# Slot tables of a mixture-of-experts kernel built in two phases instead of three, with the table work rescheduled between the expert steps

A Trainium2 kernel in raw Bass, reviewed for correctness before it was run.

## The reference

~~~python
import numpy as np
import jax
import jax.numpy as jnp
def _softmax(x, axis=-1):
    return jax.nn.softmax(x, axis=axis)
def _gelu(x):
    return jax.nn.gelu(x, approximate=True)
def _silu(x):
    return jax.nn.silu(x)
def _sigmoid(x):
    return jax.nn.sigmoid(x)
def _layernorm(x, axis=-1, eps=1e-05):
    m = jnp.mean(x, axis=axis, keepdims=True)
    v = jnp.var(x, axis=axis, keepdims=True)
    return (x - m) / jnp.sqrt(v + eps)
def _scatter_add(tgt, idx, src, axis=0):
    return tgt.at[idx].add(src)
def _segment_sum(src, seg, n):
    return jax.ops.segment_sum(src, seg, n)
kernel_name = 'mk_metaformer_d1_conv_nchw256_r4_a75ec5'
def setup_inputs(seed: int=0):
    np.random.seed(seed)
    _w = jnp.asarray
    def _rec_inputs():
        import jax
        import jax.numpy as jnp
        _gk = jax.random.key(seed)
        x = 7.22e-05 + 1 * jax.random.normal(jax.random.fold_in(_gk, 1), (8, 64, 16, 16), jnp.float32)
        return x
    x = _rec_inputs()
    def _L0_conv_setup():
        import jax, jax.numpy as jnp
        import numpy as np
        key = jax.random.key(seed)
        ks = jax.random.split(key, 7)
        B, C, H, W = (8, 64, 16, 16)
        Ck, Cv, Co = (32, 32, 64)
        s = lambda fan_in: 1.0 / np.sqrt(fan_in)
        return {'x': jax.random.normal(ks[0], (B, C, H, W), dtype=jnp.float32), 'w_kq': jax.random.normal(ks[1], (Ck, C), dtype=jnp.float32) * s(C), 'b_kq': jax.random.normal(ks[2], (Ck,), dtype=jnp.float32) * s(C), 'w_v': jax.random.normal(ks[3], (Cv, C), dtype=jnp.float32) * s(C), 'b_v': jax.random.normal(ks[4], (Cv,), dtype=jnp.float32) * s(C), 'w_o': jax.random.normal(ks[5], (Co, Cv), dtype=jnp.float32) * s(Cv), 'b_o': jax.random.normal(ks[6], (Co,), dtype=jnp.float32) * s(Cv)}
    _L0_conv_all = _L0_conv_setup()
    _L0_conv_in = {k: v for k, v in _L0_conv_all.items() if k in ('w_kq', 'b_kq', 'w_v', 'b_v', 'w_o', 'b_o')}
    del _L0_conv_all
    def _L0_ffn_setup():
        import jax, jax.numpy as jnp
        import numpy as np
        N_EXPERTS = 8
        TOP_K = 2
        key = jax.random.key(seed)
        ks = jax.random.split(key, 5)
        B, T, C, E, H = (8, 512, 64, 8, 682)
        scale = 1.0 / np.sqrt(C)
        return {'x': jax.random.normal(ks[0], (B, T, C), dtype=jnp.float32), 'router_w': jax.random.normal(ks[1], (E, C), dtype=jnp.float32) * scale, 'w1': jax.random.normal(ks[2], (E, H, C), dtype=jnp.float32) * scale, 'w2': jax.random.normal(ks[3], (E, C, H), dtype=jnp.float32) * (1.0 / np.sqrt(H)), 'w3': jax.random.normal(ks[4], (E, H, C), dtype=jnp.float32) * scale}
    _L0_ffn_all = _L0_ffn_setup()
    _L0_ffn_in = {k: v for k, v in _L0_ffn_all.items() if k in ('router_w', 'w1', 'w2', 'w3')}
    del _L0_ffn_all
    return {'x': x, 'L0_conv_w_kq': _L0_conv_in['w_kq'], 'L0_conv_b_kq': _L0_conv_in['b_kq'], 'L0_conv_w_v': _L0_conv_in['w_v'], 'L0_conv_b_v': _L0_conv_in['b_v'], 'L0_conv_w_o': _L0_conv_in['w_o'], 'L0_conv_b_o': _L0_conv_in['b_o'], 'L0_ffn_router_w': _L0_ffn_in['router_w'], 'L0_ffn_w1': _L0_ffn_in['w1'], 'L0_ffn_w2': _L0_ffn_in['w2'], 'L0_ffn_w3': _L0_ffn_in['w3']}
def reference(x, L0_conv_w_kq, L0_conv_b_kq, L0_conv_w_v, L0_conv_b_v, L0_conv_w_o, L0_conv_b_o, L0_ffn_router_w, L0_ffn_w1, L0_ffn_w2, L0_ffn_w3):
    import jax
    import jax.numpy as jnp
    def _L0_conv_ref(x, w_kq, b_kq, w_v, b_v, w_o, b_o):
        import jax, jax.numpy as jnp
        import numpy as np
        B, C, H, W = x.shape
        N = H * W
        xf = x.reshape(B, C, N)
        kq = jnp.einsum('kc,bcn->bkn', w_kq, xf) + b_kq[None, :, None]
        v = jnp.einsum('vc,bcn->bvn', w_v, xf) + b_v[None, :, None]
        sim = jnp.einsum('bkn,bkm->bnm', kq, kq)
        attn = jax.nn.softmax(sim, axis=-1)
        ctx = jnp.einsum('bnm,bvm->bvn', attn, v)
        out = jnp.einsum('ov,bvn->bon', w_o, ctx) + b_o[None, :, None]
        return out.reshape(B, -1, H, W)
    def _L0_ffn_ref(x, router_w, w1, w2, w3):
        import jax, jax.numpy as jnp
        import numpy as np
        N_EXPERTS = 8
        TOP_K = 2
        B, T, C = x.shape
        flat = x.reshape(-1, C)
        logits = flat @ router_w.T
        probs = jax.nn.softmax(logits, axis=-1)
        topk_probs, topk_idx = jax.lax.top_k(probs, TOP_K)
        topk_probs = topk_probs / (jnp.sum(topk_probs, axis=-1, keepdims=True) + 1e-09)
        onehot = jax.nn.one_hot(topk_idx, N_EXPERTS, dtype=flat.dtype)
        gates = jnp.einsum('nk,nke->ne', topk_probs, onehot)
        h1 = jnp.einsum('nc,ehc->neh', flat, w1)
        h3 = jnp.einsum('nc,ehc->neh', flat, w3)
        h = jax.nn.silu(h1) * h3
        y = jnp.einsum('neh,ech->nec', h, w2)
        out = jnp.einsum('ne,nec->nc', gates, y)
        return out.reshape(B, T, C)
    def _gn(v, G=32, eps=1e-05):
        B_, C_, H_, W_ = v.shape
        g = v.reshape(B_, G, C_ // G, H_, W_)
        m = jnp.mean(g, axis=(2, 3, 4), keepdims=True)
        s = jnp.var(g, axis=(2, 3, 4), keepdims=True)
        return ((g - m) / jnp.sqrt(s + eps)).reshape(v.shape)
    def _ln_c(v, eps=1e-06):
        m = jnp.mean(v, axis=1, keepdims=True)
        s = jnp.var(v, axis=1, keepdims=True)
        return (v - m) / jnp.sqrt(s + eps)
    def _ln_t(v, eps=1e-05):
        m = jnp.mean(v, axis=-1, keepdims=True)
        s = jnp.var(v, axis=-1, keepdims=True)
        return (v - m) / jnp.sqrt(s + eps)
    def _to_tokens(v):
        B_, C_, H_, W_ = v.shape
        return v.reshape(B_, C_, H_ * W_).transpose(0, 2, 1)
    def _from_tokens(t, like):
        B_, C_, H_, W_ = like.shape
        return t.transpose(0, 2, 1).reshape(B_, C_, H_, W_)
    x = x + _L0_conv_ref(_ln_c(x), L0_conv_w_kq, L0_conv_b_kq, L0_conv_w_v, L0_conv_b_v, L0_conv_w_o, L0_conv_b_o)
    t = _to_tokens(x)
    t = t + _L0_ffn_ref(_ln_t(t), L0_ffn_router_w, L0_ffn_w1, L0_ffn_w2, L0_ffn_w3)
    x = _from_tokens(t, x)
    return x
_drawn_inputs = setup_inputs
def setup_inputs(seed=0):
    import zlib
    import numpy as np
    out = dict(_drawn_inputs(seed))
    spreads = {}
    factors = {'L0_conv_b_kq': 4.796}
    for name, (base, spread) in spreads.items():
        noise = np.random.default_rng([zlib.crc32(name.encode()), seed]).standard_normal(out[name].shape)
        drawn = base * np.exp(spread * noise) if base else spread * noise
        out[name] = jnp.asarray(drawn.astype(out[name].dtype))
    for name, factor in factors.items():
        out[name] = (out[name] * factor).astype(out[name].dtype)
    return out
~~~

## The kernel before

This version passed the check below.

Parts that the change does not touch are left out, as marked.

~~~python
from contextlib import ExitStack
import concourse.bass as bass
from concourse import mybir
F32 = mybir.dt.float32
F32R = mybir.dt.float32r
BF16 = mybir.dt.bfloat16
I32 = mybir.dt.int32
U32 = mybir.dt.uint32
ALU = mybir.AluOpType
ACT = mybir.ActivationFunctionType
AX = mybir.AxisListType
B, C, N = 8, 64, 256
CK = 32
E, H = 8, 682
K_TOP = 2
P = 128
TILES = B * N // P
BLK = 512
NBLK = B * N // BLK
TPB = BLK // P
BPB = BLK // N
EPS = (1e-6, 1e-5)
SUB = P
HALVES = 2
PAIR = HALVES * SUB
CAP = B * N
NS = E + (K_TOP * CAP - 1) // SUB
NT = -(-NS // HALVES)
MOST = CAP // SUB
KNOWN = (2, 3, NBLK)
PHASES = len(KNOWN)
OPENED = (0, 8, 16, NS)
assert all(OPENED[p + 1] <= -(-(K_TOP * BLK * KNOWN[p] - E * (SUB - 1)) // SUB) for p in range(PHASES - 1))
RW = C + 2
ID, GATE = C, C + 1
CHUNKS = -(-H // P)
HP = CHUNKS * P
WW = HP + CHUNKS * C
STEPS = CHUNKS // 2
PARK = K_TOP * CAP
YROWS = PARK + NS * SUB
WSLOTS = 8
XRING = 8
RING = 4
HRING = 2 * STEPS
def metaformer(nc, x_tok, projections, value_output, b_o, experts, xs, ys, out):
    with ExitStack() as ctx:
        def sb(name, shape, dt=F32):
            return ctx.enter_context(nc.sbuf_tensor(name, shape, dt))
        def sem(name):
            return ctx.enter_context(nc.semaphore(name))
        bank = [ctx.enter_context(nc.psum_tensor(f"bank{i}", [P, BLK], F32)) for i in range(8)]
        ident = sb("ident", [P, P])
        neg_half = sb("neg_half", [P, TILES])
        ones_row = sb("ones_row", [1, P])
        before = sb("before", [P, P], BF16)
        ones = sb("ones", [P, P], BF16)
        order = sb("order", [P, E])
        base = sb("base", [P, E])
        steps_sub = sb("steps_sub", [P, MOST])
        upto = sb("upto", [P, E, E])
        slot_at = sb("slot_at", [P, NS])
        slot_no = sb("slot_no", [P, 1])
        y_row = sb("y_row", [P, NS], I32)
        weights = sb("weights", [P, WSLOTS, WW])
        proj = sb("proj", [P, CK + E + 1])
        wk = sb("wk", [P, P // CK, CK], F32R)
        vo = sb("vo", [CK, 3 * C + 1])
        bo = sb("bo", [1, C])
        wu = sb("wu", [P, C], F32R)
        x_sb = sb("x_sb", [P, TILES, C])
        x_bias = sb("x_bias", [P, TILES, C])
        t_sb = sb("t_sb", [P, TILES, C])
        xn = sb("xn", [P, TILES, 2, C])
        rows = sb("rows", [P, TILES, K_TOP, RW])
        parts = sb("parts", [P, 2, TILES, 6])
        moments = sb("moments", [P, 2, TILES, 2])
        variance = sb("variance", [P, 2, TILES])
        rstd = sb("rstd", [P, 2, TILES])
        x_hi = sb("x_hi", [P, NBLK, BLK], F32R)
        x_lo = sb("x_lo", [P, NBLK, BLK], F32R)
        t_cols = sb("t_cols", [C, 2, BLK])
        u_sb = sb("u_sb", [P, TILES, C + 1])
        neg_max = sb("neg_max", [P, B, 2])
        bias = sb("bias", [P, C])
        inv_sum = sb("inv_sum", [P, B, 2])
        probs = sb("probs", [P, 2, 2, N])
        probsT = sb("probsT", [P, 2, 2, N])
        kq_left = sb("kq_left", [P, 2, BLK], F32R)
        kq_right = sb("kq_right", [P, 2, BLK], F32R)
        sorted8 = sb("sorted8", [P, TILES, E])
        index8 = sb("index8", [P, TPB, E], U32)
        chosen = sb("chosen", [P, TILES, K_TOP, E])
        taken = sb("taken", [P, NBLK, TPB, E], BF16)
        in_block = sb("in_block", [P, E])
        carry = sb("carry", [P, NBLK + 1, E], BF16)
        place = sb("place", [P, TPB, K_TOP, E])
        pos = sb("pos", [P, NBLK, TPB * K_TOP], I32)
        shift = sb("shift", [P, TILES, E])
        expo = sb("expo", [P, TILES, E])
        total = sb("total", [P, TILES])
        share = sb("share", [P, TILES])
        taken_by = sb("taken_by", [P, PHASES, E])
        over = sb("over", [P, E, MOST])
        full = sb("full", [P, E])
        upto_full = sb("upto_full", [P, E, E])
        ends = sb("ends", [P, E])
        given = sb("given", [P, E])
        used = sb("used", [P, PHASES, E])
        begin = sb("begin", [P, E])
        left = sb("left", [P, E])
        passed = sb("passed", [P, NS, E - 1])
        starts = sb("starts", [P, NS, E - 1])
        owner = sb("owner", [P, NS])
        first = sb("first", [P, NS])
        of_owner = sb("of_owner", [P, NS, E])
        starts_e = sb("starts_e", [P, NS, E])
        owned = sb("owned", [P, NS])
        row_at = sb("row_at", [P, NS])
        limit = sb("limit", [P, NS])
        table = sb("table", [P, 2, NS], I32)
        keep = sb("keep", [P, NS], I32)
        zeros = sb("zeros", [P, E * CAP * RW // (NBLK * P)])
        x_in = sb("x_in", [P, XRING, HALVES, RW])
        x_pairs = sb("x_pairs", [P, 2, HALVES, 2, C])
        x_cols = sb("x_cols", [P, 2, PAIR])
        act_sb = sb("act_sb", [P, 3, BLK])
        hid = sb("hid", [P, HRING, BLK])
        y_cols = sb("y_cols", [P, 2, P])
        y_out = sb("y_out", [P, RING, HALVES, C])
        y_in = sb("y_in", [P, TILES, K_TOP, C])
        total_y = sb("total_y", [P, TILES, C])
        result = sb("result", [P, B, P])
        wv, wo = vo[:, 0:2 * C], vo[:, 2 * C:3 * C]
        bk, bv = proj[:, CK + E:], vo[:, 3 * C:]
        x_loaded = [sem("x_loaded_first"), sem("x_loaded_rest")]
        consts_loaded = sem("consts_loaded")
        consts_made, ident_zeroed = sem("consts_made"), sem("ident_zeroed")
        ones_made, tables_made = sem("ones_made"), sem("tables_made")
        dve_step = sem("dve_step")
        dve_consts = sem("dve_consts")
        moments_ready = sem("moments_ready")
        variance_ready = sem("variance_ready")
        rstd_ready = sem("rstd_ready")
        xn_ready = sem("xn_ready")
        xT_done, x_hi_ready, x_lo_ready = sem("xT_done"), sem("x_hi_ready"), sem("x_lo_ready")
        kq_done, kq_hi_ready, kq_lo_ready = sem("kq_done"), sem("kq_hi_ready"), sem("kq_lo_ready")
        kq_stacked = [sem("kq_stacked_act"), sem("kq_stacked_dve")]
        u_done, u_copied = sem("u_done"), sem("u_copied")
        wu_done, bias_done, bias_added = sem("wu_done"), sem("bias_done"), sem("bias_added")
        bias_copied = sem("bias_copied")
        sim_done = sem("sim_done")
        max_ready = sem("max_ready")
        probs_ready = sem("probs_ready")
        probsT_done = sem("probsT_done")
        probsT_copied = [sem("probsT_copied_dve"), sem("probsT_copied_act")]
        attn_done = sem("attn_done")
        sum_inverted = sem("sum_inverted")
        t_ready = sem("t_ready")
        tn_ready = sem("tn_ready")
        tnT_done = sem("tnT_done")
        t_cols_ready = sem("t_cols_ready")
        logits_done, logits_read = sem("logits_done"), sem("logits_read")
        taken_ready, carry_ready = sem("taken_ready"), sem("carry_ready")
        rank_done, rank_read = sem("rank_done"), sem("rank_read")
        pos_ready, gates_ready = sem("pos_ready"), sem("gates_ready")
        shifted, exponents = sem("shifted"), sem("exponents")
        zeros_made, xs_cleared = sem("zeros_made"), sem("xs_cleared")
        dispatched = [sem(f"dispatched{p}") for p in range(PHASES)]
        counted, counts_ready = sem("counted"), sem("counts_ready")
        keep_ready, table_ready = sem("keep_ready"), sem("table_ready")
        w_loaded = [sem(f"w_loaded{i}") for i in range(WSLOTS)]
        x_in_loaded = [sem(f"x_in_loaded{i}") for i in range(XRING)]
        x_paired, y_row_ready = sem("x_paired"), sem("y_row_ready")
        x_turned, x_cols_ready = sem("x_turned"), sem("x_cols_ready")
        h1_done, h3_done = sem("h1_done"), sem("h3_done")
        silu_done, hid_done, hid_used = sem("silu_done"), sem("hid_done"), sem("hid_used")
        y_copied, y_turned, gated = sem("y_copied"), sem("y_turned"), sem("gated")
        y_scattered = [sem(f"y_scattered{i}") for i in range(RING)]
        y_loaded = [sem(f"y_loaded{q}") for q in range(NBLK)]
        pair_added, summed = sem("pair_added"), sem("summed")
        result_turned, result_ready = sem("result_turned"), sem("result_ready")
        stored = sem("stored")
        S_BANK, PT_BANK, O_BANK, U_BANK = bank[0:2], bank[2:4], bank[4], bank[5]
        T_BANK, K_BANK = bank[6], bank[7]
        H1_BANK, H3_BANK, Y_BANK, X_BANK, R_BANK = bank[0:2], bank[2:5], bank[5], bank[6], bank[7]
        CONST_DMAS = 3
        TABLES = 9 + PHASES
        PER_TILE = 16 * HALVES
        def halves(i):
            return range(min(HALVES, NS - HALVES * i))
        def live(i, columns):
            n = len(halves(i))
            return columns.rearrange("p (c q) -> p c q", q=PAIR)[:, :, 0:n * SUB]
        def tiles(k):
            return slice(TPB * k, TPB * (k + 1))
        def phase_of(k):
            return next(p for p in range(PHASES) if k < KNOWN[p])
        def pairs_of(p):
            return range(-(-OPENED[p] // HALVES), -(-OPENED[p + 1] // HALVES))
        block = ctx.enter_context(nc.Block())
        @block.sync
        def _(sp):
            own = (tiles(0), slice(TPB, TILES))
            sp.dma_start(x_sb[:, own[0], :], x_tok[:, own[0], :]).then_inc(x_loaded[0], 16)
            sp.dma_start(proj[:], projections).then_inc(consts_loaded, 16)
            sp.dma_start(vo[:], value_output).then_inc(consts_loaded, 16)
# ... lines 208 to 220 left out
            for p in range(PHASES):
                blocks = KNOWN[p] - (KNOWN[p - 1] if p else 0)
                sp.wait_ge(table_ready, p + 1)
                for i in pairs_of(p):
# ... lines 225 to 250 left out
        def _(pool):
# ... lines 252 to 296 left out
            for p in range(PHASES):
                count_up(slot_at[:, OPENED[p]:OPENED[p + 1]], [[SUB, OPENED[p + 1] - OPENED[p]]], 0, 0)
            count_up(slot_no[:], [[1, 1]], 0, 1)
            count_up(y_row[:], [[SUB, NS]], PARK, 1)
            nc.gpsimd.affine_select(out=upto[:], in_=upto[:], compare_op=ALU.is_ge, fill=0.0, base=0,
                                    pattern=[[1, E], [-1, E]], channel_multiplier=0).then_inc(tables_made, 1)
# ... lines 303 to 420 left out
        def _(dve):
# ... lines 422 to 525 left out
            def positions(k):
                dve.wait_ge(rank_done, k + 1)
                rank = K_BANK[:, 0:TPB * E].rearrange("p (t e) -> p t e", e=E)
                for p in range(PHASES - 1):
                    if KNOWN[p] == k:
                        count(p, K_BANK[:, TPB * E:(TPB + 1) * E])
                nc.vector.tensor_tensor(place[:], chosen[:, tiles(k), :, :],
                                        rank.unsqueeze(2).to_broadcast([P, TPB, K_TOP, E]),
                                        ALU.mult).then_inc(rank_read, 1)
                dve.wait_ge(rank_read, k + 1)
                with nc.allow_low_precision(reason="row numbers: whole and below 2^24"):
                    nc.vector.tensor_reduce(pos[:, k, :].rearrange("p (t c) -> p t c", c=K_TOP), place[:], AX.X,
                                            ALU.add).then_inc(pos_ready, 1)
            def count(p, sums):
                nc.vector.tensor_tensor(taken_by[:, p, :], sums, base[:], ALU.subtract).then_inc(counts_ready, 1)
            def subtiles_of_experts(p):
                dve.wait_ge(counts_ready, p + 1)
                last = p == PHASES - 1
                dims = [P, E, MOST]
                chain(nc.vector.scalar_tensor_tensor(out=over[:], in0=taken_by[:, p, :].unsqueeze(2).to_broadcast(dims),
                                                     scalar=float(SUB - 1) if last else 0.0,
                                                     in1=steps_sub[:].unsqueeze(1).to_broadcast(dims),
                                                     op0=ALU.add, op1=ALU.is_ge))
                chain(nc.vector.tensor_reduce(full[:], over[:], AX.X, ALU.add))
                if p > 0:
                    chain(nc.vector.tensor_tensor(full[:], full[:], used[:, p - 1, :], ALU.subtract))
                chain(nc.vector.tensor_tensor(upto_full[:], upto[:], full[:].unsqueeze(1).to_broadcast([P, E, E]),
                                              ALU.mult))
                chain(nc.vector.tensor_reduce(ends[:], upto_full[:], AX.X, ALU.add))
            def owners_of_slots(p):
                own = slice(OPENED[p], OPENED[p + 1])
                n = OPENED[p + 1] - OPENED[p]
                chain(nc.vector.tensor_scalar(given[:], ends[:], float(SUB), None, ALU.mult))
                end = given[:, 0:E - 1].unsqueeze(1).to_broadcast([P, n, E - 1])
                chain(nc.vector.tensor_tensor(passed[:, own, :], slot_at[:, own].unsqueeze(2).to_broadcast([P, n, E - 1]),
                                              end, ALU.is_ge))
                chain(nc.vector.tensor_reduce(owner[:, own], passed[:, own, :], AX.X, ALU.add))
                nc.vector.tensor_copy(table[:, 0, own], owner[:, own]).then_inc(dve_step, 1)
                steps[0] += 1
                chain(nc.vector.tensor_tensor(starts[:, own, :], passed[:, own, :], end, ALU.mult))
                chain(nc.vector.tensor_reduce(first[:, own], starts[:, own, :], AX.X, ALU.max))
                chain(nc.vector.tensor_tensor(row_at[:, own], slot_at[:, own], first[:, own], ALU.subtract))
            def rows_of_slots(p):
                own = slice(OPENED[p], OPENED[p + 1])
                n = OPENED[p + 1] - OPENED[p]
                all_e = [P, n, E]
                if p == 0:
                    nc.vector.scalar_tensor_tensor(out=table[:, 1, own], in0=owner[:, own], scalar=float(CAP),
                                                   in1=row_at[:, own], op0=ALU.mult, op1=ALU.add).then_inc(table_ready, 1)
                    return
                chain(nc.vector.scalar_tensor_tensor(out=begin[:], in0=used[:, p - 1, :], scalar=float(SUB), in1=base[:],
                                                     op0=ALU.mult, op1=ALU.add))
                chain(nc.vector.tensor_tensor(of_owner[:, own, :], order[:].unsqueeze(1).to_broadcast(all_e),
                                              owner[:, own].unsqueeze(2).to_broadcast(all_e), ALU.is_equal))
                chain(nc.vector.tensor_tensor(starts_e[:, own, :], of_owner[:, own, :],
                                              begin[:].unsqueeze(1).to_broadcast(all_e), ALU.mult))
                chain(nc.vector.tensor_reduce(owned[:, own], starts_e[:, own, :], AX.X, ALU.add))
                chain(nc.vector.tensor_tensor(owned[:, own], owned[:, own], row_at[:, own], ALU.add))
                nc.vector.tensor_scalar(table[:, 1, own], owned[:, own], float(E * CAP - SUB), None, ALU.min
                                        ).then_inc(table_ready, 1)
            def used_up(p):
                chain(nc.vector.tensor_scalar(given[:], ends[:], float(OPENED[p + 1] - OPENED[p]), None, ALU.min))
                before_ = slice(0, E - 1)
                if p == 0:
                    chain(nc.vector.tensor_copy(used[:, p, :], given[:]))
                else:
                    chain(nc.vector.tensor_tensor(used[:, p, :], used[:, p - 1, :], given[:], ALU.add))
                chain(nc.vector.tensor_tensor(used[:, p, 1:], used[:, p, 1:], given[:, before_], ALU.subtract))
            def occupancy(p):
                own = slice(OPENED[p], OPENED[p + 1])
                n = OPENED[p + 1] - OPENED[p]
                all_e = [P, n, E]
                chain(nc.vector.scalar_tensor_tensor(out=left[:], in0=used[:, p - 1, :], scalar=-float(SUB),
                                                     in1=taken_by[:, p, :], op0=ALU.mult, op1=ALU.add))
                chain(nc.vector.tensor_tensor(of_owner[:, own, :], of_owner[:, own, :],
                                              left[:].unsqueeze(1).to_broadcast(all_e), ALU.mult))
                chain(nc.vector.tensor_reduce(owned[:, own], of_owner[:, own, :], AX.X, ALU.add))
                chain(nc.vector.tensor_tensor(limit[:, own], owned[:, own], row_at[:, own], ALU.subtract))
                nc.vector.tensor_tensor(keep[:, own], limit[:, own], slot_no[:].to_broadcast([P, n]), ALU.is_gt
                                        ).then_inc(keep_ready, 1)
            nc.vector.memset(ones_row[:], 1.0).then_inc(dve_consts, 1)
            nc.vector.memset(u_sb[:, :, C:C + 1], 1.0).then_inc(dve_consts, 1)
            dve.wait_ge(x_loaded[0], 16)
            statistics(0, 0, x_sb)
            dve.wait_ge(consts_loaded, 16 * CONST_DMAS)
            whole = proj[:, 0:CK].unsqueeze(1).to_broadcast([P, P // CK, CK])
            chain(nc.vector.tensor_copy(wk[:], whole))
            nc.vector.tensor_tensor(wk[C:P], whole[C:P], wk[C:P].bitcast(F32), ALU.subtract).then_inc(dve_consts, 1)
            normalise_x(0)
            dve.wait_ge(wu_done, 1)
            chain(nc.vector.tensor_copy(wu[:], bank[0][:, 0:C]))
            nc.vector.tensor_tensor(wu[C:P, :], bank[0][C:P, 0:C], wu[C:P, :].bitcast(F32),
                                    ALU.subtract).then_inc(dve_consts, 1)
            dve.wait_ge(bias_done, 1)
            nc.vector.tensor_copy(bias[:], bank[1][:, 0:C]).then_inc(bias_copied, 1)
            x_low(0)
            dve.wait_ge(x_loaded[1], 16)
            statistics(0, 1, x_sb)
            kq_low(0)
            normalise_x(1)
            row_max(0)
            row_max(1)
            x_low(1)
            probsT_copy(0)
            statistics(0, 2, x_sb)
            kq_low(1)
            statistics(0, 3, x_sb)
            for k in range(NBLK):
                if k >= 1:
                    probsT_copy(BPB * k)
                if k + 1 < NBLK:
                    row_max(BPB * (k + 1))
                    row_max(BPB * (k + 1) + 1)
                if k == 0:
                    normalise_x(2)
                if k >= 1:
                    normalise_t(k - 1)
                if k + 2 < NBLK:
                    x_low(k + 2)
                residual(BPB * k)
                residual(BPB * k + 1)
                t_statistics(k)
                if k + 2 < NBLK:
                    kq_low(k + 2)
                if k + 3 < NBLK:
                    normalise_x(k + 3)
                if k >= 2:
                    weigh(k - 2)
                    positions(k - 2)
                if 1 <= k < NBLK - 1:
                    choose(k - 1)
            normalise_t(NBLK - 1)
            choose(NBLK - 2)
            weigh(NBLK - 2)
            positions(NBLK - 2)
            subtiles_of_experts(0)
            owners_of_slots(0)
            rows_of_slots(0)
            choose(NBLK - 1)
            weigh(NBLK - 1)
            positions(NBLK - 1)
            dve.wait_ge(counted, 1)
            count(PHASES - 1, U_BANK[:, 0:E])
            def pair_up(i):
                slot, n = i % XRING, len(halves(i))
                dve.wait_ge(x_in_loaded[slot], PER_TILE * (i // XRING) + 16 * n)
                if i >= 2:
                    dve.wait_ge(x_turned, i - 1)
                nc.vector.tensor_copy(x_pairs[:, i % 2, 0:n, :, :], x_in[:, slot, 0:n, 0:C].unsqueeze(2)
                                      .to_broadcast([P, n, 2, C])).then_inc(x_paired, 1)
                own = slice(HALVES * i, HALVES * i + n)
                ids = x_in[:, slot, 0:n, ID].bitcast(I32)
                if own.stop <= OPENED[PHASES - 1]:
                    nc.vector.tensor_copy(y_row[:, own], ids).then_inc(y_row_ready, 1)
                else:
                    dve.wait_ge(keep_ready, 1)
                    nc.vector.copy_predicated(y_row[:, own], keep[:, own], ids).then_inc(y_row_ready, 1)
            def multiply(g):
                dve.wait_ge(silu_done, g + 1)
                dve.wait_ge(h3_done, g + 1)
                if g >= HRING:
                    dve.wait_ge(hid_used, g - HRING + 1)
                i = g // STEPS
                nc.vector.tensor_tensor(live(i, hid[:, g % HRING, :]), live(i, H3_BANK[g % 3][:]),
                                        live(i, act_sb[:, g % 3, :]), ALU.mult).then_inc(hid_done, 1)
            def gate(i):
                dve.wait_ge(y_turned, i + 1)
                if i >= RING:
                    dve.wait_ge(y_scattered[i % RING], PER_TILE * (i // RING))
                n = len(halves(i))
                nc.vector.tensor_tensor(y_out[:, i % RING, 0:n, :],
                                        R_BANK[:, 0:C * n].rearrange("p (h c) -> p h c", c=C),
                                        x_in[:, i % XRING, 0:n, GATE:GATE + 1].to_broadcast([P, n, C]),
                                        ALU.mult).then_inc(gated, 1)
            def tables_between(i, s):
                if (i, s) == (0, 0):
                    used_up(0)
                    subtiles_of_experts(1)
                elif (i, s) == (0, 1):
                    owners_of_slots(1)
                elif (i, s) == (1, 0):
                    rows_of_slots(1)
                elif (i, s) == (1, 2):
                    used_up(1)
                elif (i, s) == (2, 1):
                    subtiles_of_experts(2)
                elif (i, s) == (3, 0):
                    owners_of_slots(2)
                elif (i, s) == (4, 0):
                    rows_of_slots(2)
                elif (i, s) == (5, 0):
                    occupancy(2)
            pair_up(0)
            pair_up(1)
            for i in range(NT):
                for s in range(STEPS):
                    multiply(STEPS * i + s)
                    if s == 0 and i + 2 < NT:
                        pair_up(i + 2)
                    tables_between(i, s)
                if i >= 2:
                    gate(i - 2)
            gate(NT - 2)
            gate(NT - 1)
            for q in range(NBLK):
                dve.wait_ge(y_loaded[q], 16)
                nc.vector.tensor_tensor(total_y[:, tiles(q), :], y_in[:, tiles(q), 0, :], y_in[:, tiles(q), 1, :],
                                        ALU.add).then_inc(pair_added, 1)
                dve.wait_ge(pair_added, q + 1)
                nc.vector.tensor_tensor(total_y[:, tiles(q), :], total_y[:, tiles(q), :], t_sb[:, tiles(q), :],
                                        ALU.add).then_inc(summed, 1)
        @block.tensor
        def _(pe):
            def transpose_x(k):
                pe.wait_ge(xn_ready, k + 1)
                if k >= 1:
                    pe.wait_ge(x_lo_ready, k)
                for t in range(TPB):
                    ins = nc.tensor.transpose(T_BANK[:, P * t:P * (t + 1)], xn[:, TPB * k + t, :, :], ident[:])
                ins.then_inc(xT_done, 1)
            def key_query(k):
                pe.wait_ge(x_hi_ready, k + 1)
                if k >= 1:
                    pe.wait_ge(kq_lo_ready, k)
                nc.tensor.matmul(K_BANK[:], wk[:], x_hi[:, k, :], start=True, stop=False)
                pe.wait_ge(x_lo_ready, k + 1)
                nc.tensor.matmul(K_BANK[:], wk[:], x_lo[:, k, :], start=False, stop=True).then_inc(kq_done, 1)
            def value_out(k):
                if k >= 1:
                    pe.wait_ge(u_copied, k)
                for t in range(TPB):
                    for part, ends_ in ((x_hi, (True, False)), (x_lo, (False, True))):
                        ins = nc.tensor.matmul(U_BANK[:, C * t:C * (t + 1)], part[:, k, P * t:P * (t + 1)],
                                               wu[:], start=ends_[0], stop=ends_[1])
                ins.then_inc(u_done, 1)
            def similarity(b):
                k, i0 = b // BPB, N * (b % BPB)
                pe.wait_ge(kq_stacked[0], 2 * (k + 1))
                pe.wait_ge(kq_stacked[1], 2 * (k + 1))
                if b >= 2:
                    pe.wait_ge(probs_ready, 2 * (b - 1))
                for i in range(2):
                    ins = nc.tensor.matmul(S_BANK[b % 2][:, N * i:N * (i + 1)],
                                           kq_left[:, k % 2, i0 + P * i:i0 + P * (i + 1)],
                                           kq_right[:, k % 2, i0:i0 + N], start=True, stop=True)
                ins.then_inc(sim_done, 1)
            def transpose_probs(b):
                pe.wait_ge(probs_ready, 2 * (b + 1))
                if b >= 2:
                    pe.wait_ge(probsT_copied[b % 2], b // 2)
                for i in range(2):
                    for j in range(2):
                        ins = nc.tensor.transpose(PT_BANK[b % 2][:, N * j + P * i:N * j + P * (i + 1)],
                                                  probs[:, b % 2, i, P * j:P * (j + 1)], ident[:])
                ins.then_inc(probsT_done, 1)
            def attend(b):
                at = (b % BPB) * 2 * (C + 1)
                pe.wait_ge(probsT_copied[b % 2], b // 2 + 1)
                pe.wait_ge(u_copied, b // BPB + 1)
                if b >= 2:
                    pe.wait_ge(t_ready, TPB * (b // BPB))
                for i in range(2):
                    for j in range(2):
                        ins = nc.tensor.matmul(O_BANK[:, at + (C + 1) * i:at + (C + 1) * (i + 1)],
                                               probsT[:, b % 2, j, P * i:P * (i + 1)], u_sb[:, 2 * b + j, :],
                                               start=(j == 0), stop=(j == 1))
                ins.then_inc(attn_done, 1)
            def transpose_t(k):
                pe.wait_ge(tn_ready, k + 1)
                pe.wait_ge(x_lo_ready, NBLK)
                if k >= 1:
                    pe.wait_ge(t_cols_ready, k)
                for t in range(TPB):
                    ins = nc.tensor.transpose(T_BANK[0:C, P * t:P * (t + 1)], rows[:, TPB * k + t, 0, 0:C], ident[:])
                ins.then_inc(tnT_done, 1)
            def route(k):
                pe.wait_ge(t_cols_ready, k + 1)
                pe.wait_ge(u_copied, NBLK)
                if k >= 1:
                    pe.wait_ge(logits_read, k)
                for t in range(TPB):
                    ins = nc.tensor.matmul(U_BANK[:, E * t:E * (t + 1)], t_cols[:, k % 2, P * t:P * (t + 1)],
                                           proj[0:C, CK:CK + E], start=True, stop=True)
                ins.then_inc(logits_done, 1)
            def rank(k):
                pe.wait_ge(taken_ready, k + 1)
                pe.wait_ge(tables_made, TABLES)
                pe.wait_ge(kq_lo_ready, NBLK)
                if k >= 1:
                    pe.wait_ge(rank_read, k)
                    pe.wait_ge(carry_ready, k)
                nc.tensor.matmul(K_BANK[:, 0:TPB * E], before[:], taken[:, k, :, :], start=True, stop=False)
                for t in range(TPB - 1):
                    nc.tensor.matmul(K_BANK[:, E * (t + 1):TPB * E], ones[:],
                                     taken[:, k, t:t + 1, :].to_broadcast([P, TPB - 1 - t, E]),
                                     start=False, stop=False)
                if k in KNOWN:
                    nc.tensor.matmul(K_BANK[:, TPB * E:(TPB + 1) * E], ones[:], carry[:, k, :], start=False, stop=False)
                nc.tensor.matmul(K_BANK[:, 0:TPB * E], ones[:], carry[:, k:k + 1, :].to_broadcast([P, TPB, E]),
                                 start=False, stop=True).then_inc(rank_done, 1)
            pe.wait_ge(consts_loaded, 16 * CONST_DMAS)
            pe.wait_ge(consts_made, 2)
            pe.wait_ge(dve_consts, 2)
            nc.tensor.matmul(bank[0][:, 0:C], wv, wo, start=True, stop=True).then_inc(wu_done, 1)
            nc.tensor.matmul(bank[1][:, 0:C], bv.to_broadcast([CK, P]), wo, start=True, stop=False)
            nc.tensor.matmul(bank[1][:, 0:C], ones_row[:], bo[:], start=False, stop=True).then_inc(bias_done, 1)
            transpose_x(0)
            pe.wait_ge(dve_consts, 4)
            key_query(0)
            value_out(0)
            pe.wait_ge(bias_copied, 1)
            similarity(0)
            similarity(1)
            transpose_x(1)
            transpose_probs(0)
            transpose_probs(1)
            key_query(1)
            value_out(1)
            for k in range(NBLK):
                if k >= 1:
                    transpose_probs(BPB * k)
                    transpose_probs(BPB * k + 1)
                if k + 1 < NBLK:
                    similarity(BPB * (k + 1))
                    similarity(BPB * (k + 1) + 1)
                attend(BPB * k)
                if k + 2 < NBLK:
                    transpose_x(k + 2)
                attend(BPB * k + 1)
                if k + 2 < NBLK:
                    key_query(k + 2)
                    value_out(k + 2)
                if k >= 1:
                    transpose_t(k - 1)
                if k >= 2:
                    rank(k - 2)
                if k >= 1:
                    route(k - 1)
            transpose_t(NBLK - 1)
            rank(NBLK - 2)
            route(NBLK - 1)
            rank(NBLK - 1)
            pe.wait_ge(logits_read, NBLK)
            pe.wait_ge(carry_ready, NBLK)
            nc.tensor.matmul(U_BANK[:, 0:E], ones[:], carry[:, NBLK, :], start=True, stop=True).then_inc(counted, 1)
            def turn_x(i):
                pe.wait_ge(x_paired, i + 1)
                if i == 0:
                    pe.wait_ge(t_cols_ready, NBLK)
                else:
                    pe.wait_ge(x_cols_ready, i)
                for h in halves(i):
                    ins = nc.tensor.transpose(X_BANK[:, P * h:P * (h + 1)], x_pairs[:, i % 2, h, :, :], ident[:])
                ins.then_inc(x_turned, 1)
            def up(g):
                i, s = divmod(g, STEPS)
                if s == 0:
                    pe.wait_ge(x_cols_ready, i + 1)
                    for h in halves(i):
                        j = HALVES * i + h
                        pe.wait_ge(w_loaded[j % WSLOTS], 16 * (j // WSLOTS + 1))
                if g >= 2:
                    pe.wait_ge(silu_done, g - 1)
                if g >= 3:
                    pe.wait_ge(hid_done, g - 2)
                for half in range(2):
                    at = P * (2 * s + half)
# ... lines 893 to 947 left out
def kernel(**inputs):
# ... lines 949 to 958 left out
    arrays = {
        "x_tok": a["x"].reshape(B, C, N // P, P).transpose(3, 0, 2, 1).reshape(P, TILES, C),
        "projections": np.concatenate([np.tile(a["L0_conv_w_kq"].T, (2, 1)), np.tile(a["L0_ffn_router_w"].T, (2, 1)),
                                       np.tile(a["L0_conv_b_kq"], P // CK)[:, None]], axis=1),
# ... lines 963 to 969 left out
    args = [nc.dram_tensor(k, v.shape, F32, kind="ExternalInput").ap() for k, v in arrays.items()]
    out = nc.dram_tensor("out", (B, C, N), F32, kind="ExternalOutput").ap()
    xs = nc.dram_tensor("xs", (E * CAP, RW), F32).ap()
    ys = nc.dram_tensor("ys", (YROWS, C), F32).ap()
# ... lines 974 to 977 left out
~~~

## The change

The kernel sorts routed tokens into 128-row slots per expert. It opens those slots in phases, so that the rows of the first slots can be loaded before all four token blocks have been routed. This version drops the middle phase: the first 8 slots still open once two blocks are counted, and the other 31 open once all four are. One round of small VectorE table instructions goes away, and the remaining work (owners, rows and occupancy of the last phase) moves earlier into the gaps of the first expert pairs.

~~~diff
--- before.py
+++ after.py
@@ -26,11 +26,11 @@
 CAP = B * N
 NS = E + (K_TOP * CAP - 1) // SUB
 NT = -(-NS // HALVES)
 MOST = CAP // SUB
-KNOWN = (2, 3, NBLK)
+KNOWN = (2, NBLK)
 PHASES = len(KNOWN)
-OPENED = (0, 8, 16, NS)
+OPENED = (0, 8, NS)
 assert all(OPENED[p + 1] <= -(-(K_TOP * BLK * KNOWN[p] - E * (SUB - 1)) // SUB) for p in range(PHASES - 1))
 RW = C + 2
 ID, GATE = C, C + 1
 CHUNKS = -(-H // P)
@@ -704,18 +704,10 @@
                 elif (i, s) == (0, 1):
                     owners_of_slots(1)
                 elif (i, s) == (1, 0):
                     rows_of_slots(1)
-                elif (i, s) == (1, 2):
-                    used_up(1)
-                elif (i, s) == (2, 1):
-                    subtiles_of_experts(2)
-                elif (i, s) == (3, 0):
-                    owners_of_slots(2)
-                elif (i, s) == (4, 0):
-                    rows_of_slots(2)
-                elif (i, s) == (5, 0):
-                    occupancy(2)
+                elif (i, s) == (2, 0):
+                    occupancy(1)
             pair_up(0)
             pair_up(1)
             for i in range(NT):
                 for s in range(STEPS):
~~~

## The check

The check is the build for the chip, then a run in the instruction-level simulator with its race detector on. The run must end, and the outputs must be finite and agree with the reference within bounds. The ways it can end:

A. it passes
B. a data race: two accesses to the same memory (SBUF, PSUM or DRAM) that nothing orders, a PSUM bank conflict among them
C. a semaphore race: a wait that different increments can meet, or an increment or clear that is not ordered with a wait and can change what the wait sees
D. deadlock or hang: instructions wait on each other for ever, whether the build finds the cycle, the simulator stops, or the run times out
E. NaN or inf turns up in an output or on the way
F. wrong values: finite, but they differ from the reference by more than the check allows
G. a read of memory that was never written or still holds another tile's data, or an access out of bounds
H. the build refuses the kernel: no space, an operand or instruction that the hardware rules do not allow, or a check of the builder such as low-precision accumulation
I. the chip stops the program with an error

## The review, before the run

**Constants.** `NBLK` = 4, `NS` = 8 + 4095//128 = 39, `NT` = 20 and `STEPS` = 3. `KNOWN = (2, NBLK)` gives `PHASES` = 2, and `OPENED = (0, 8, 39)`. The assert needs 8 <= ceil((2048 - 1016)/128) = 9, which holds. `pairs_of(0)` is 0..3 and `pairs_of(1)` is 4..19, so no pair straddles the boundary.

**Counts per phase.**
- `rank` issues the extra count matmul on `if k in KNOWN`, now only at k = 2. `positions` reads it on `KNOWN[p] == k`, also only at k = 2. The two sides match.
- `counts_ready` gets 1 there and 1 from `count(PHASES - 1, U_BANK...)`, so it reaches 2. `subtiles_of_experts(1)` waits for 2. Safe.
- `TABLES = 9 + PHASES` follows the loop of `count_up(slot_at...)`, which also runs once per phase. Safe as far as the text shows.
- `phase_of` sends blocks 2 and 3 to phase 1, and `blocks` on the sync queue is 2 for that phase. The counts agree.

**Table data.**
- `used_up(0)` at (0,0) comes before `subtiles_of_experts(1)`, which subtracts `used[:, 0, :]`.
- `owners_of_slots(1)` at (0,1) and `rows_of_slots(1)` at (1,0) follow in order.
- `rows_of_slots(1)` raises `table_ready` to 2. The sync queue can then load pair 4, which `pair_up(4)` needs at (2,0). Safe.
- `of_owner`, `left` and `row_at` are all written before `occupancy(1)` reads them. Slices of 31 slots fit their `NS`-sized tensors.
- The last phase adds `SUB - 1` to its counts through `last = p == PHASES - 1`, now p = 1. Correct.

**`keep_ready`, the place that deserves the least trust.** Its only visible increment is the last instruction of `occupancy`. Its wait is in `pair_up`, on the same engine: `if own.stop <= OPENED[PHASES - 1]` takes the plain copy, otherwise `dve.wait_ge(keep_ready, 1)`.

In the old version `OPENED[2]` was 16, so the first pair to wait was 8 (own 16..18). `pair_up(8)` ran at trip i = 6, and `occupancy(2)` had run at (5,0). That left one trip of margin.

Now `OPENED[1]` is 8. Pair 3 has own 6..8 and takes the plain copy. Pair 4 has own 8..10, and 10 > 8, so it waits. The loop body is, in order:

- `multiply(STEPS * i + s)`
- `if s == 0 and i + 2 < NT: pair_up(i + 2)`
- `tables_between(i, s)`

At (i, s) = (2, 0) the VectorE stream therefore holds `multiply(6)`, then `pair_up(4)`, and only then `occupancy(1)`. `pair_up(4)` issues its `x_pairs` copy and then waits for `keep_ready >= 1`. The increment that would satisfy it lies behind that wait in the same stream.

The Trainium skill's page "Trainium Architecture — The Big Picture" says each engine runs its own instruction stream with one program counter. VectorE therefore cannot pass the wait to reach `occupancy(1)`.

The other engines drain and stop. TensorE can still turn pair 4, but no further `hid_done` or `gated` appears. No store completes, and the run cannot end.

Moving `occupancy(1)` to (1,1) or (1,2) would repair it. Its inputs are ready after `rows_of_slots(1)` at (1,0).

**Could something fail earlier?** Phase 0, pairs 0 to 3 and the routing keep the order that passed before. PSUM use loses one small matmul in `K_BANK` and gains nothing. Dtypes are those of the old last phase, so a refused build is unlikely. Numerics are never reached.

Chances: A 2%, B 1%, C 1%, D 93%, E 0%, F 1%, G 1%, H 1%, I 0%.

Forecast: D

## The result

The version deadlocked.

~~~text
DeadlockException: Deadlock detected!
simulate(): machine quiescent with 43 timeline(s) still parked — deadlock:
  core 0 I-1374: parked on SemWait { wait: SyncWait { sync_type: semaphore, id: 184, ant_name: Some("gated"), wait_mode: sem_ge_imm, wait_value: Some(1), wait_reg: None }, receive_overhead_ns: 8 }
  core 0 I-1673: parked on SemWait { wait: SyncWait { sync_type: semaphore, id: 177, ant_name: Some("h1_done"), wait_mode: sem_ge_imm, wait_value: Some(11), wait_reg: None }, receive_overhead_ns: 4 }
  core 0 I-2405: parked on SemWait { wait: SyncWait { sync_type: semaphore, id: 155, ant_name: Some("keep_ready"), wait_mode: sem_ge_imm, wait_value: Some(1), wait_reg: None }, receive_overhead_ns: 7 }
  core 0 I-2406: parked on DeviceAcquire { device: Engine { engine: DVE, component: WAIT_STAGE }, role: OTHER, parts: DeviceParts { mask: 65535, mode: 0 } }
  core 0 I-2408: parked on DeviceAcquire { device: Engine { engine: DVE, component: WAIT_STAGE }, role: OTHER, parts: DeviceParts { mask: 65535, mode: 0 } }
  core 0 I-2410: parked on DeviceAcquire { device: Engine { engine: DVE, component: WAIT_STAGE }, role: OTHER, parts: DeviceParts { mask: 65535, mode: 0 } }
  core 0 I-2412: parked on DeviceAcquire { device: Engine { engine: DVE, component: WAIT_STAGE }, role: OTHER, parts: DeviceParts { mask: 65535, mode: 0 } }
  core 0 I-2414: parked on DeviceAcquire { device: Engine { engine: DVE, component: WAIT_STAGE }, role: OTHER, parts: DeviceParts { mask: 65535, mode: 0 } }
  core 0 I-2417: parked on DeviceAcquire { device: Engine { engine: DVE, component: WAIT_STAGE }, role: OTHER, parts: DeviceParts { mask: 65535, mode: 0 } }
  core 0 I-3255: parked on DeviceAcquire { device: Engine { engine: PE, component: WAIT_STAGE }, role: OTHER, parts: DeviceParts { mask: 65535, mode: 0 } }
  core 0 I-3255: parked on SemWait { wait: SyncWait { sync_type: semaphore, id: 180, ant_name: Some("hid_done"), wait_mode: sem_ge_imm, wait_value: Some(8), wait_reg: None }, receive_overhead_ns: 29 }
  core 0 I-3256: parked on DeviceAcquire { device: Engine { engine: PE, component: WAIT_STAGE }, role: OTHER, parts: DeviceParts { mask: 65535, mode: 0 } }
  core 0 I-3257: parked on DeviceAcquire { device: Engine { engine: PE, component: WAIT_STAGE }, role: OTHER, parts: DeviceParts { mask: 65535, mode: 0 } }
  core 0 I-3258: parked on DeviceAcquire { device: Engine { engine: PE, component: WAIT_STAGE }, role: OTHER, parts: DeviceParts { mask: 65535, mode: 0 } }
[cut]
~~~

## The repair

A later version passed the same check. Against the failing version:

~~~diff
--- before.py
+++ after.py
@@ -699,19 +699,19 @@
                                         ALU.mult).then_inc(gated, 1)
             def tables_between(i, s):
                 if (i, s) == (0, 0):
                     used_up(0)
                     subtiles_of_experts(1)
                 elif (i, s) == (0, 1):
                     owners_of_slots(1)
                 elif (i, s) == (1, 0):
                     rows_of_slots(1)
-                elif (i, s) == (2, 0):
+                elif (i, s) == (1, 2):
                     occupancy(1)
             pair_up(0)
             pair_up(1)
             for i in range(NT):
                 for s in range(STEPS):
                     multiply(STEPS * i + s)
                     if s == 0 and i + 2 < NT:
                         pair_up(i + 2)
                     tables_between(i, s)
~~~

## Why

**The lines that cause it.** In `pair_up(i)` a pair takes a plain copy `if own.stop <= OPENED[PHASES - 1]:`, and otherwise it runs `dve.wait_ge(keep_ready, 1)`. The only increment of `keep_ready` in the printed code is the last instruction of `occupancy`, on the same engine.

The change set `OPENED = (0, 8, NS)`, so the threshold `OPENED[PHASES - 1]` fell from 16 to 8. Pair 3 covers slots 6 to 7, its `own.stop` is 8, and it copies. Pair 4 covers slots 8 to 9, its `own.stop` is 10, and it waits. Before the change the first pair to wait was pair 8.

The change also scheduled `occupancy(1)` at `(i, s) == (2, 0)`.

**Order in the VectorE stream.** In the trip i = 2, s = 0 the loop emits:

1. `multiply(6)`;
2. `pair_up(i + 2)`, which is `pair_up(4)` and holds the wait for `keep_ready`;
3. `tables_between(2, 0)`, which is `occupancy(1)` and holds the increment.

The waiter comes first and the holder second, in one in-order stream. The wait needs an increment that can only issue after the wait has ended. VectorE is therefore waiting on itself.

**How the message fits.** `keep_ready` is parked at `wait_value: Some(1)`, and further instructions are parked behind it on the DVE `WAIT_STAGE`.

The multiplies for g = 0 to 6 give seven increments of `hid_done`. TensorE is parked on `hid_done` at 8, which is the value `up(10)` asks for in `pe.wait_ge(hid_done, g - 2)`. A wait in the omitted TensorE lines could ask for the same number.

The wait for `h1_done` at 11 agrees with `up(10)` not having completed. The line that holds that wait is omitted.

`gated` is parked at 1 because the first `gate` call, `gate(0)`, stands at the end of the trip i = 2, which VectorE never reaches. These three parked waits are consequences of the first.

**The repair.** Its only changed line makes the condition `(i, s) == (1, 2)`. `occupancy(1)` now follows `multiply(5)` in trip 1, one step before `pair_up(4)`, with `multiply(6)` between them. Its inputs are older still: `used_up(0)` ran at (0,0), `row_at` was written by `owners_of_slots(1)` at (0,1), and `of_owner` by `rows_of_slots(1)` at (1,0). `keep` for the whole last phase is then computed before pair 4 uses it, and the single increment satisfies the waits of pairs 4 to 19.

This is a cure: the wait itself stays and still orders `keep` before `copy_predicated`. The repaired version passed the same check with `KNOWN`, `OPENED` and the shortened phase list unchanged. Two phases are therefore sound as far as the check goes, and only the place of `occupancy(1)` had to move.

**What the evidence does not settle.** The tool output is cut and the DMA queues' code is largely omitted, so not every parked instruction can be assigned to a line. The slot (1,1) should serve as well by code order; not run.

## On a chip

It would hang a chip too. The code puts the wait and its only visible increment in one engine's stream in the wrong order, and the Trainium skill's page "Debugging Trainium Hangs" lists unsatisfiable semaphore waits among the kernel-level causes of a hang. No chip run is shown.

## The review in hindsight

The forecast and the cause were right. The deciding step was to carry the new threshold into the loop: "Pair 4 has own 8..10, and 10 > 8, so it waits", and then to write out the emission order inside trip (2, 0), where `pair_up(4)` stands before `occupancy(1)`. The comparison with the old margin, pair 8 against (5,0), showed why the same structure had worked. Of the two places it proposed, (1,1) and (1,2), the repair took (1,2).

Two remarks on the aftermath were loose. "TensorE can still turn pair 4" was stated without support, since the lines that place `turn_x` in TensorE's stream are omitted; the run shows TensorE parked on `hid_done` and does not say whether the turn was reached. The words "no further `hid_done` or `gated` appears" are true but may suggest that some `gated` had come, while the first one, from `gate(0)`, was never issued. Neither touches the conclusion.

## What to carry to other kernels

When a change moves a threshold that decides which trip first takes a wait, recompute that trip and find the increment that must precede it. If wait and increment are on the same engine, write out the emission order inside that one trip, helper by helper: a call placed one line too late can be a deadlock. A prefetch such as `pair_up(i + 2)` reaches the wait two trips before its index suggests.
